# Gated attention block with routed and shared experts over sixteen sequences

A Trainium2 kernel in raw Bass, and a series of changes to it. Each change is traced through the code, then its result is given.

`turn_a(i)` merges instruction streams for several sequences: `pre(i + 2)` normalises x, projects it to q and k, rotates these, splits them into bf16 parts and stores them as stacks in DRAM, while `core(i)` finds row maxima for sequence `i + 1` and computes exponentials and attention around sequence `i`. `max_unit` multiplies into the `MX` banks and the vector engine reduces them; `max_end` then splits the maxima into three bf16 parts, transposes them in PSUM, copies them to `rmax_T` and stores them as extra rows of the q stack. `exp_loads` reloads the stacks, so the products of `exp_unit` in the `ST` banks already carry the maxima. `post`, `scatter`, the gate steps, the shared expert and the routed experts follow. All order comes from explicit semaphores and from the in-order queue of each engine; `Events` gives one semaphore a repeating list of named increments.

## The inputs

The reference program's inputs, by name, type and shape:

~~~text
L0_attn_x: float32 [16, 512, 128]
L0_attn_qkv_w: float32 [384, 128]
L0_attn_qkv_b: float32 [384]
L0_attn_proj_w: float32 [128, 128]
L0_attn_proj_b: float32 [128]
L0_ffn_router_w: float32 [160, 128]
L0_ffn_expert_bias: float32 [160]
L0_ffn_w_gate: float32 [160, 64, 128]
L0_ffn_w_down: float32 [160, 128, 64]
L0_ffn_w_gate_shared: float32 [64, 128]
L0_ffn_w_down_shared: float32 [128, 64]
L0_c: float32 [16, 128]
L0_wmod: float32 [128, 768]
~~~

## The kernel

This version passes the check below. Parts that the changes do not touch are left out, as marked.

~~~python
from contextlib import ExitStack
import concourse.bass as bass
import concourse.mybir as mybir
from concourse.alu_op_type import AluOpType as ALU
F32, BF16, I32, U32 = mybir.dt.float32, mybir.dt.bfloat16, mybir.dt.int32, mybir.dt.uint32
ACT = mybir.ActivationFunctionType
AX = mybir.AxisListType
P = 128
NB, S, D = 16, 512, 128
NT = S // P
H, HD = 16, 8
NE, TOPK, INTER = 160, 8, 64
NPAGE = NE + NB * S * TOPK // P
GRP = 4
NGRP = NPAGE // GRP
PCOL = -(-NPAGE // P)
SLOTS = 8
MAXROW = 48
Q_RUNS = ((0, (0, 0, 0)), (3, (1, 1)), (5, (2,)))
K_RUNS = ((0, (0, 1, 2)), (3, (0, 1)), (5, (0,)))
EPS = 1e-5
SCALE = 1.0 / HD ** 0.5
NEG = -3.0e38
WROW = INTER + D
TAKEN = float(2 ** 18)
TILES = 8
DEEP = 8
AHEAD = 4
SWITCH = 56
PUTS = 68
class Events:
    def __init__(self, sem, names):
        self.sem, self.names, self.k = sem, names, 0
    def done(self, ins, name):
        assert self.names[self.k % len(self.names)] == name, (name, self.names[self.k % len(self.names)])
        self.k += 1
        ins.then_inc(self.sem, 1)
    def wait(self, eng, name, n):
        wait(eng, self.sem, n * len(self.names) + self.names.index(name) + 1)
def wait(eng, sem, value):
    if value > 0:
        eng.wait_ge(sem, value)
def merge(*streams):
    timed = []
    for order, (steps, start, end, *lag) in enumerate(streams):
# ... lines 46 to 51 left out
def run(eng_name, eng, steps):
    for step in steps:
        if eng_name in step:
            step[eng_name](eng)
def build(nc, x, wts, brow, wexp, wds, const, constb, restb, out):
    with ExitStack() as ctx:
        def sb(name, shape, dt=F32):
            return ctx.enter_context(nc.sbuf_tensor(name, shape, dt))
        def sem(name):
            return ctx.enter_context(nc.semaphore(name))
        qd = nc.dram_tensor("q_stacks", (NB, 2, 64, 8 * S), BF16, kind="Internal").ap()
        kd = nc.dram_tensor("k_stacks", (NB, 2, 64, 8 * S), BF16, kind="Internal").ap()
        pages = nc.dram_tensor("pages", (NPAGE * P, D), F32, kind="Internal").ap()
        results = nc.dram_tensor("results", (NPAGE * P, D), F32, kind="Internal").ap()
        eb_d = nc.dram_tensor("eb_parts", (1, 3 * NE), BF16, kind="Internal").ap()
        ends_d = nc.dram_tensor("page_ends", (1, NB * NE), F32, kind="Internal").ap()
        table_d = nc.dram_tensor("page_table", (PCOL * P,), I32, kind="Internal").ap()
# ... lines 69 to 156 left out
        rows = sb("rows", [1, 2, 2, NE])
        filled = sb("filled", [1, NE], BF16)
        fill = sb("fill", [1, NE])
        total = sb("total", [1, NE])
        newp_i = sb("newp_i", [1, NE], I32)
        newp = sb("newp", [1, NE])
        endp = sb("endp", [1, 2, NE])
        curd = sb("curd", [1, NE])
        bank = [ctx.enter_context(nc.psum_tensor(f"bank{i}", [P, 512], F32)) for i in range(8)]
        MX, ST, PV, MA, MB = bank[0:2], bank[2:5], bank[5], bank[6], bank[7]
        s_const, s_x, s_zero, s_set, s_zfill, s_rest = (
            sem(n) for n in ("s_const", "s_x", "s_zero", "s_set", "s_zfill", "s_rest"))
        s_modd, s_modp, s_moda = sem("s_modd"), sem("s_modp"), sem("s_moda")
        s_eb, s_ebd = sem("s_eb"), sem("s_ebd")
        pre_d = Events(sem("pre_d"), ["stats", "aggr", "var", "xn", "q_a", "q_b", "q", "k_a", "k_b", "k"])
        pre_g = Events(sem("pre_g"), ["rstd", "q_rest", "q_3", "k_rest", "k_3"])
        pre_a = Events(sem("pre_a"), ["hT", "q_1", "q_2", "k_1", "v", "k_2"])
        pre_p = Events(sem("pre_p"), ["T", "q_a", "q_b", "k_a", "k_b", "v"])
        s_store = {"q": sem("s_store_q"), "k": sem("s_store_k")}
        s_mxp, s_mxd = sem("s_mxp"), sem("s_mxd")
        fin_d = Events(sem("fin_d"), ["m1", "rest", "m2", "m3"])
        s_finp, s_fina, s_mstore = sem("s_finp"), sem("s_fina"), sem("s_mstore")
        s_ldm = [sem(f"s_ldm{c}") for c in range(4)]
        s_lde = [sem(f"s_lde{c}") for c in range(4)]
        s_exp, s_exa = sem("s_exp"), sem("s_exa")
        s_pv, s_ov, s_ot, s_rd, s_on, s_vx = (sem(n) for n in ("s_pv", "s_ov", "s_ot", "s_rd", "s_on", "s_vx"))
        post_p = Events(sem("post_p"), ["onT", "proj", "attT", "h2T", "log0", "log1", "cnt", "bc", "z0", "z1", "h2"])
# ... lines 184 to 193 left out
        SETDONE = 7
# ... lines 195 to 197 left out
        def plain_rows(e, n):
            for w, d in enumerate((qd, kd)):
                e.dma_start(d[bass.ds(n, 1), :, MAXROW:64].rearrange("o a r (g t) -> (r g) (o a) t", t=S),
                            rest_rows[:, w:w + 1, :].broadcast_to([P, 2, S])).then_inc(s_rest, 16)
        setup = [
# ... lines 203 to 214 left out
            {"pool": lambda e: [
# ... lines 216 to 218 left out
             "dve": lambda e: [
# ... lines 220 to 226 left out
                e.memset(free_rows[:, :, :], 0.0).then_inc(s_set, 1)]},
            {"act": lambda e: [e.wait_ge(s_const, 96),
                               e.activation(sig_c[:, :], col["cT"], ACT.Exp, scale=-1.0).then_inc(s_moda, 1)]},
            {"dve": lambda e: [e.wait_ge(s_moda, 1),
                               e.tensor_scalar(sig_c[:, :], sig_c[:, :], 1.0, None, ALU.add).then_inc(s_modd, 1),
# ... lines 232 to 240 left out
            {"dve": lambda e: [
                e.wait_ge(s_modp, 1),
                e.tensor_copy(mod[:, :, :], MA[:, 0:6 * NB].rearrange("p (j n) -> p j n", n=NB)).then_inc(s_modd, 1),
                e.wait_ge(s_modd, 4),
                e.tensor_scalar(gsign[:, :, :], mod[:, 2::3, :], 0.0, 2.0, ALU.is_ge, ALU.mult).then_inc(s_modd, 1),
                e.tensor_scalar(gneg[:, :, :], mod[:, 2::3, :], -1.0, 0.25, ALU.mult, ALU.max).then_inc(s_modd, 1),
                e.wait_ge(s_modd, 6),
                e.tensor_tensor(gabs[:, :, :], mod[:, 2::3, :], gneg[:, :, :], ALU.max).then_inc(s_modd, 1),
                e.wait_ge(s_modd, 7),
                e.scalar_tensor_tensor(out=mod[:, 2::3, :], in0=gsign[:, :, :], scalar=-1.0, in1=gabs[:, :, :],
                                       op0=ALU.add, op1=ALU.mult).then_inc(s_modd, 1),
                e.tensor_scalar(mod[:, 1::3, :], mod[:, 1::3, :], 1.0, None, ALU.add).then_inc(s_modd, 1),
                e.tensor_scalar(bpv[:, :], MA[:, 6 * NB:6 * NB + 1], col["bp"], None, ALU.add).then_inc(s_modd, 1),
                e.wait_ge(s_modd, 10),
                e.tensor_scalar(ga_bp[:, :], mod[:, 2, :], bpv[:, 0:1], None, ALU.mult).then_inc(s_modd, 1),
# ... lines 256 to 268 left out
        MODDONE = 11
        def xtile(n, t):
            return xr[:, bass.ds(n * NT + t, 1), :].rearrange("p o d -> p (o d)")
        def seq(n):
            return xr[:, bass.ds(n * NT, NT), :]
        def mcol(j, n):
            return mod[:, j, bass.ds(n, 1)]
        def x_loads(first, last):
            return [{"sp": lambda e: e.dma_start(
                xr[:, first * NT:last * NT, :].rearrange("p (n t) d -> p n t d", t=NT),
                x[first:last].rearrange("n (t p) d -> p n t d", p=P)).then_inc(s_x, 16)}]
        ZG = 4
        Z0 = (NE // GRP + S * TOPK // P // GRP) // ZG
        ZN = S * TOPK // P // GRP // ZG
        def clear(e, z):
            dst = pages[bass.ds(z * (ZG * GRP * P), ZG * GRP * P), :].rearrange("(b p r) c -> p b (r c)", b=ZG, p=P)
            src = free_rows[:, :, :].rearrange("p (o r) c -> p o (r c)", o=1).broadcast_to([P, ZG, GRP * D])
            e.dma_start(dst, src).then_inc(s_zfill, 16)
        def first_clears():
            return [{"sp": lambda e, z=z: [e.wait_ge(s_set, SETDONE), clear(e, z)]} for z in range(Z0)]
        def clears(n):
            return [{"sp": lambda e, z=z: clear(e, n * ZN + (Z0 - ZN + z))} for z in range(ZN)]
        def pre(n):
# ... lines 292 to 313 left out
                    pre_g.wait(e, "rstd", n)
                    pre_p.wait(e, "T", n - 1)
                for t in (2 * half, 2 * half + 1):
                    last = e.tensor_scalar(xn[:, t, :], xtile(n, t), mv[:, t, 0:1], rstd[:, t:t + 1],
                                           ALU.subtract, ALU.mult)
                if half == 1:
                    pre_d.done(last, "xn")
            def tr(e):
                pre_d.wait(e, "xn", n)
                if n == 0:
                    e.wait_ge(s_const, 96)
                    e.wait_ge(s_modd, MODDONE)
                for t in range(NT):
                    last = e.transpose(MA[:, t * P:(t + 1) * P], xn[:, t, :], ident)
                pre_p.done(last, "T")
            def modulate(e):
                pre_p.wait(e, "T", n)
                pre_a.done(e.activation(hT[:, :], MA[:, :], ACT.Identity, bias=mcol(0, n), scale=mcol(1, n)), "hT")
            steps.append({"dve": lambda e: norm(e, 0)})
            steps.append({"dve": lambda e: norm(e, 1), "pe": tr, "act": modulate})
            stores = []
            for w, prev in (("q", None), ("k", "q")):
                def proj_a(e, w=w, prev=prev):
                    if prev is None:
                        pre_a.wait(e, "hT", n)
                    else:
                        pre_d.wait(e, prev + "_b", n)
                    pre_p.done(e.matmul(MA[:, :], col["w" + w], hT[:, :], start=True, stop=True), w + "_a")
                def rope_a(e, w=w):
                    pre_p.wait(e, w + "_a", n)
# ... lines 344 to 347 left out
                def proj_b(e, w=w):
                    pre_d.wait(e, w + "_a", n)
                    pre_p.done(e.matmul(MA[:, :], col["w" + w + "r"], hT[:, :], start=True, stop=True), w + "_b")
# ... lines 351 to 354 left out
                def turned(e, w=w):
                    pre_d.wait(e, w + "_b", n)
                    pre_g.wait(e, "k_rest" if w == "q" else "q_rest", n - 1 if w == "q" else n)
                    pre_d.done(e.tensor_tensor(full[:, :], rot_a[:, :], rot_b[:, :], ALU.add), w)
                def part1(e, w=w):
                    pre_d.wait(e, w, n)
                    wait(e, s_store[w], 16 * 6 * n)
                    pre_a.done(e.activation(part[w][:, 0, :], full[:, :], ACT.Identity), w + "_1")
                def rest1(e, w=w):
                    pre_a.wait(e, w + "_1", n)
                    pre_g.wait(e, "k_3" if w == "q" else "q_3", n - 1 if w == "q" else n)
                    pre_g.done(e.tensor_tensor(rest[:, :], full[:, :], part[w][:, 0, :], ALU.subtract),
                               w + "_rest")
                def part2(e, w=w):
                    pre_g.wait(e, w + "_rest", n)
                    pre_a.done(e.activation(part[w][:, 1, :], rest[:, :], ACT.Identity), w + "_2")
                def part3(e, w=w):
                    pre_a.wait(e, w + "_2", n)
                    pre_g.done(e.tensor_tensor(part[w][:, 2, :], rest[:, :], part[w][:, 1, :], ALU.subtract),
                               w + "_3")
                def store(e, w=w):
                    pre_g.wait(e, w + "_3", n)
                    stacks = (qd if w == "q" else kd)[bass.ds(n, 1)].rearrange("o a r (g t) -> (o a) r g t", t=S)
                    for first, parts in (Q_RUNS if w == "q" else K_RUNS):
                        m = len(parts)
                        for par in range(2):
                            dst = stacks[par, first * 8:(first + m) * 8].rearrange("(s r) g t -> (r g) s t", s=m)
                            src = part[w][par * 64:(par + 1) * 64, parts[0]:parts[0] + (1 if w == "q" else m), :]
                            e.dma_start(dst, src.broadcast_to([64, m, S]) if w == "q" and m > 1 else src) \
                             .then_inc(s_store[w], 16)
# ... lines 385 to 395 left out
            def v_keep(e):
                pre_p.wait(e, "v", n)
                pre_a.done(e.activation(vh[:, bass.ds(n, 1), :].rearrange("p o t -> p (o t)"), MA[:, :],
                                        ACT.Identity), "v")
# ... lines 400 to 402 left out
        UNITS = 10
        def unit_half(u, pieces):
            if u >= 8:
                return [(0,) + pieces[2][0], (1,) + pieces[2][1]]
            return [(u // 4,) + p for p in pieces[u % 4 // 2]]
        MAX_PIECES = (((3, 0),), ((2, 0), (0, 3 * P)), ((1, 0), (1, 2 * P)))
        EXP_PIECES = (((0, 0),), ((1, 0), (3, 3 * P)), ((2, 0), (2, 2 * P)))
        def max_loads(n, quads):
            def load(e, c):
                if c == 0:
                    wait(e, s_rest, 32 * (n + 1))
                for w in "qk":
                    wait(e, s_store[w], 16 * 6 * (n + 1))
                wait(e, s_mxp, n * 4 * UNITS + (c - 1) * UNITS)
                e.dma_start(qm[:, c % 2, :, :].rearrange("p h t -> p (h t)"), stack(qd, n, c)).then_inc(s_ldm[c], 16)
                e.dma_start(km[:, c % 2, :, :].rearrange("p h t -> p (h t)"), stack(kd, n, c)).then_inc(s_ldm[c], 16)
            return [{"sp": lambda e, c=c: load(e, c)} for c in quads]
        def max_unit(n, g):
            c, u = divmod(g, UNITS)
            par = 1 - u % 2
            rows_ = slice(64 * par, 64 * par + 64)
            pieces = unit_half(u, MAX_PIECES)
            def begin(e):
                if u == 0:
                    e.wait_ge(s_ldm[c], 32 * (n + 1))
                if g < 2:
                    wait(e, s_fina, n)
                else:
                    wait(e, s_mxd, n * 4 * UNITS + g - 1)
            def product(e, k):
                h, i, c0 = pieces[k]
                last = e.matmul(MX[g % 2][:, c0:c0 + (i + 1) * P], qm[rows_, c % 2, h, i * P:(i + 1) * P],
                                km[rows_, c % 2, h, 0:(i + 1) * P], start=True, stop=True, skip_group_check=True)
                if k == len(pieces) - 1:
                    last.then_inc(s_mxp, 1)
            def reduce(e):
                e.wait_ge(s_mxp, n * 4 * UNITS + g + 1)
                if g == 0:
                    fin_d.wait(e, "rest", n - 1)
                for h, i, c0 in pieces:
                    last = e.tensor_tensor_reduce(
                        out=masked[:, g % 2, c0:c0 + (i + 1) * P], in0=MX[g % 2][:, c0:c0 + (i + 1) * P],
                        in1=mask_w[:, S - (i + 1) * P:S], scale=1.0, scalar=NEG, op0=ALU.add, op1=ALU.max,
                        accum_out=rmax[:, par, 2 * c + h, i:i + 1])
                last.then_inc(s_mxd, 1)
            return begin, product, len(pieces), reduce
        def max_end(n):
            def split(e):
                flat = rmax[:, :, :, :].rearrange("p a h i -> p (a h i)")
                e.wait_ge(s_mxd, (n + 1) * 4 * UNITS)
                wait(e, s_finp, n)
                fin_d.done(e.tensor_scalar(rmax_part[:, 0, :], flat, -1.0, None, ALU.mult), "m1")
                fin_d.wait(e, "m1", n)
                fin_d.done(e.scalar_tensor_tensor(out=rmax_rest[:, :], in0=flat, scalar=-1.0,
                                                  in1=rmax_part[:, 0, :], op0=ALU.mult, op1=ALU.subtract), "rest")
                fin_d.wait(e, "rest", n)
                fin_d.done(e.tensor_copy(rmax_part[:, 1, :], rmax_rest[:, :]), "m2")
                fin_d.wait(e, "m2", n)
                fin_d.done(e.tensor_tensor(rmax_part[:, 2, :], rmax_rest[:, :], rmax_part[:, 1, :],
                                           ALU.subtract), "m3")
            mx_b = MX[0][:, :].bitcast(BF16)
            def turn(e):
                fin_d.wait(e, "m3", n)
                for j in range(3):
                    last = e.transpose(mx_b[0:64, j * P:(j + 1) * P], rmax_part[:, j, :], identb)
                last.then_inc(s_finp, 1)
            def keep(e):
                e.wait_ge(s_finp, n + 1)
                wait(e, s_mstore, 32 * n)
                e.activation(rmax_T[:, :], mx_b[0:64, 0:3 * P], ACT.Identity).then_inc(s_fina, 1)
            def store(e):
                wait(e, s_fina, n + 1)
                for par in range(2):
                    dst = qd[bass.ds(n, 1), par].rearrange("o r t -> (o r) t")[MAXROW:MAXROW + 3, :]
                    e.dma_start(dst.rearrange("r (g t) -> g r t", t=P),
                                rmax_T[32 * par:32 * par + 32, :].rearrange("g (r t) -> g r t", t=P)) \
                     .then_inc(s_mstore, 16)
            return split, turn, keep, store
        def stack(d, n, c):
            return d[bass.ds(n, 1)].rearrange("o a r t -> (o a r) t")[:, 2 * c * S:(2 * c + 2) * S]
        def exp_place(h, par, j):
            if j == 2:
                return 8 + par, 2 * P * h
            return (0 if j == 0 else 4) + 2 * h + par, 3 * P if j == 3 else 0
        def exp_loads(n, quads):
            def load(e, c):
                wait(e, s_mstore, 32 * (n + 1))
                wait(e, s_exp, n * 4 * UNITS + (c - 1) * UNITS)
                e.dma_start(qe[:, c % 2, :, :].rearrange("p h t -> p (h t)"), stack(qd, n, c)).then_inc(s_lde[c], 16)
                e.dma_start(ke[:, c % 2, :, :].rearrange("p h t -> p (h t)"), stack(kd, n, c)).then_inc(s_lde[c], 16)
            return [{"sp": lambda e, c=c: load(e, c)} for c in quads]
        def exp_unit(n, g):
            c, u = divmod(g, UNITS)
            par = u % 2
            rows_ = slice(64 * par, 64 * par + 64)
            pieces = unit_half(u, EXP_PIECES)
            prev = 3 if g >= 3 else g + 4 * UNITS - max(k for k in range(4 * UNITS) if k % 3 == g % 3)
            def begin(e):
                if u == 0:
                    e.wait_ge(s_lde[c], 32 * (n + 1))
                wait(e, s_exa, n * 4 * UNITS + g - prev + 1)
            def product(e, k):
                h, j, c0 = pieces[k]
                e.matmul(ST[g % 3][:, c0:c0 + S - j * P], ke[rows_, c % 2, h, j * P:(j + 1) * P],
                         qe[rows_, c % 2, h, j * P:S], start=(k == 0), stop=True, skip_group_check=True)
            def hide(e, pick, at):
                m, gap = len(pieces), pieces[-1][2]
                out_ = ST[g % 3][:, at:at + P // 2] if m == 1 else \
                    ST[g % 3][:, 0:2 * gap].rearrange("p (m q) -> p m q", m=2)[:, :, at:at + P // 2] if 2 * gap <= S else \
                    ST[g % 3][:, 0:S].rearrange("p (m q) -> p m q", q=P)[:, 0::3, at:at + P // 2]
                over = late[rows_, 0:P // 2]
                if m == 2:
                    over = over.rearrange("p (m q) -> p m q", m=1).broadcast_to([P // 2, 2, P // 2])
                return e.matmul(out_, pick[rows_, :], over, start=False, stop=True, skip_group_check=True)
            def step(e, k):
                if k < len(pieces):
                    product(e, k)
                elif k == len(pieces):
                    hide(e, pick_lo, 0)
                else:
                    hide(e, pick_hi, P // 2).then_inc(s_exp, 1)
            def expo(e):
                e.wait_ge(s_exp, n * 4 * UNITS + g + 1)
                if u == 0:
                    wait(e, s_pv, 4 * n + c - 1)
                slot = (c % 2) * UNITS + exp_place(pieces[0][0], par, pieces[0][1])[0]
                e.activation(prob[:, slot, :], ST[g % 3][:, :], ACT.Exp, scale=SCALE).then_inc(s_exa, 1)
            return begin, step, len(pieces) + 2, expo
        def pair(*units):
            def pe(e):
                for begin, product, _, _ in units:
                    begin(e)
                    product(e, 0)
                for k in range(1, 4):
                    for _, product, n, _ in units:
                        if k < n:
                            product(e, k)
            return pe
        def attend(q):
            n, c = divmod(q, 4)
            def vx(e):
                wait(e, s_pv, 4 * (n - 1) + c + 1)
                if n == 0:
                    e.wait_ge(s_zero, 2)
                pre_a.wait(e, "v", n)
                e.activation(v_ext[:, :, 4 * c:4 * c + 4, 0:HD],
                             vh[:, bass.ds(n, 1), :].rearrange("p o (t h d) -> p (o t) h d", t=NT, d=HD)
                             [:, :, 4 * c:4 * c + 4, :], ACT.Identity).then_inc(s_vx, 1)
            def product(e, j):
                e.wait_ge(s_exa, n * 4 * UNITS + c * UNITS + (6, 8, 10, 8)[j])
                if j == 0:
                    e.wait_ge(s_vx, 4 * n + c + 1)
                    wait(e, s_on, 4 * n + c)
                for g in range(4):
                    u, c0 = exp_place(g // 2, g % 2, j)
                    last = e.matmul(PV[32 * g:32 * g + 32, j * P:S], v_ext[:, j, 4 * c + g, :],
                                    prob[:, (c % 2) * UNITS + u, c0:c0 + S - j * P],
                                    start=(j == 0), stop=(j == 2), skip_group_check=True)
                if j == 2:
                    last.then_inc(s_pv, 1)
            def take(e):
                e.wait_ge(s_pv, 4 * n + c + 1)
                wait(e, s_ot, 4 * n + c - 1)
                e.activation(oT[:, c % 2, :], PV[:, :], ACT.Identity).then_inc(s_ov, 1)
            def turn(e):
                e.wait_ge(s_ov, 4 * n + c + 1)
                for t in range(NT):
                    last = e.transpose(PV[:, t * P:(t + 1) * P], oT[:, c % 2, t * P:(t + 1) * P], ident)
                last.then_inc(s_ot, 1)
            def norm(e):
                heads = PV[:, :].rearrange("p (t g d) -> p t g d", t=NT, g=4)
                e.wait_ge(s_ot, 4 * n + c + 1)
                wait(e, s_on, 4 * n + c)
                e.reciprocal(rden[:, :, :], heads[:, :, :, HD]).then_inc(s_rd, 1)
                e.wait_ge(s_rd, 4 * n + c + 1)
                if c == 0:
                    post_p.wait(e, "onT", n - 1)
                e.tensor_tensor(onorm[:, :, 32 * c:32 * c + 32].rearrange("p t (g d) -> p t g d", g=4),
                                heads[:, :, :, 0:HD],
                                rden[:, :, :].rearrange("p t (g o) -> p t g o", o=1)
                                .broadcast_to([P, NT, 4, HD]), ALU.mult).then_inc(s_on, 1)
            return [{"act": vx}] + [{"pe": lambda e, j=j: product(e, j)} for j in (0, 1, 3, 2)] \
                + [{"act": take}, {}, {"pe": turn, "dve": norm}]
        LAG = 0
        def core(i):
            nm = i + 1 if 0 <= i + 1 < NB else None
            steps = []
            todo_m = list(range(4 * UNITS)) if nm is not None else []
            todo_e = [(q, u) for q in range(4 * i - 1, 4 * i + 3) if 0 <= q < 4 * NB for u in range(UNITS)]
            alone = max(len(todo_m) - len(todo_e), 0)
            split, turn, keep, store = max_end(nm) if nm is not None else (None,) * 4
            while todo_m or todo_e:
                gm, ge = [], []
                if todo_m:
                    gm, todo_m = todo_m[:2], todo_m[2:]
                if todo_e and 4 * UNITS - len(todo_m) > alone:
                    ge, todo_e = todo_e[:2], todo_e[2:]
                behind = [attend(q - 1)[u - LAG:u - LAG + 2] if u >= LAG else []
                          for q, u in ge[:1] if q > 0]
                behind = behind[0] if behind else []
                if gm:
                    units = [max_unit(nm, g) for g in gm]
                    steps.append({"pe": pair(*units), "dve": lambda e, us=units: [u[3](e) for u in us]})
                    for g in gm:
                        if g in (UNITS + 1, 2 * UNITS + 1):
                            steps.extend(max_loads(nm, [g // UNITS + 1]))
                    if not todo_m:
                        steps.append({"dve": split})
                steps += behind[0:1]
                if ge:
                    units = [exp_unit(q // 4, q % 4 * UNITS + u) for q, u in ge]
                    steps.append({"pe": pair(*units), "act": lambda e, us=units: [u[3](e) for u in us]})
                steps += behind[1:2]
            if nm is not None:
                steps.append({"pe": turn, "act": keep, "sp": store})
            if i == NB:
                steps += attend(4 * NB - 1)
            return steps
        def scatter(e, n, t, k):
            if t == 0 and k == 0:
                post_d.wait(e, "pos_s", n)
                post_a.wait(e, "h2", n)
                wait(e, s_zfill, 16 * (Z0 + ZN * n))
            e.indirect_dma_start(
# ... lines 627 to 629 left out
        def over_rank(a):
            return a[:, :, :].rearrange("p t (k o) -> p t k o", o=1).broadcast_to([P, NT, TOPK, TOPK])
        def over_place(a):
            return a[:, :, :].rearrange("p t (o k) -> p t o k", o=1).broadcast_to([P, NT, TOPK, TOPK])
        def post(n):
            steps = []
            P_, A_, D_, G_ = post_p, post_a, post_d, post_g
# ... lines 637 to 642 left out
            def on_keep(e):
                P_.wait(e, "onT", n)
                D_.wait(e, "at1", n - 1)
                A_.done(e.activation(onT, MB[:, :], ACT.Identity), "onT")
            steps.append({"pe": on_turn, "act": on_keep})
            def proj(e):
                A_.wait(e, "onT", n)
                P_.done(e.matmul(MB[:, :], col["wp"], onT, start=True, stop=True), "proj")
            def gate(e):
                P_.wait(e, "proj", n)
                A_.done(e.activation(att, MB[:, :], ACT.Identity, bias=ga_bp[:, bass.ds(n, 1)],
                                     scale=mcol(2, n)), "att")
# ... lines 655 to 660 left out
            def residual(e):
                P_.wait(e, "attT", n)
                D_.done(e.tensor_tensor(seq(n), seq(n), MB[:, :].rearrange("p (t d) -> p t d", d=D), ALU.add), "x1")
# ... lines 664 to 674 left out
            def rs(e):
                D_.wait(e, "var", n)
                G_.done(e.tensor_tensor(rstd2[:, :], var2[:, :], mhalf[:, :], ALU.pow), "rstd")
            steps += [{"pe": att_turn, "dve": residual}, {"dve": measure, "pool": rs}, {}]
            def norm(e, half):
# ... lines 680 to 684 left out
                if half == 1:
                    D_.done(last, "xn")
            def turn(e):
                D_.wait(e, "xn", n)
                for t in range(NT):
                    last = e.transpose(MB[:, t * P:(t + 1) * P], xn2[:, t, :], ident)
                P_.done(last, "h2T")
# ... lines 692 to 699 left out
            for half in range(2):
                def route(e, half=half):
                    A_.wait(e, "h2T_keep" if half == 0 else "log0", n)
                    if n == 0 and half == 0:
                        e.wait_ge(s_ebd, 32)
# ... lines 705 to 739 left out
            def choose(e):
                D_.wait(e, "cut", n)
                P_.wait(e, "z1", n - 1)
                D_.done(e.tensor_scalar(chosen[:, :, :], logit_cut[:, :, :], NEG, None, ALU.is_equal), "chosen")
# ... lines 744 to 751 left out
            def sig(e):
                D_.wait(e, "v8", n)
                G_.wait(e, "hit", n - 1)
                A_.done(e.activation(sg[:, :, :], v8[:, :, :], ACT.Exp, scale=-1.0), "sig")
# ... lines 756 to 799 left out
            def spread(e):
                D_.wait(e, "filled", n)
                P_.done(e.matmul(MB[:, 0:2 * NE], ones_row[:, :], rows[:, now, :, :].rearrange("p a k -> p (a k)"),
                                 start=True, stop=True), "bc")
# ... lines 804 to 808 left out
            def ends_store(e):
                D_.wait(e, "endp", n)
                e.dma_start(ends_d[:, bass.ds(n * NE, NE)], endp[:, now, :]).then_inc(s_ends, 16)
# ... lines 812 to 857 left out
            def back_keep(e):
                P_.wait(e, "h2", n)
                wait(e, s_scat, 16 * NT * TOPK * n)
                A_.done(e.activation(h2[:, :, :], MB[:, :].rearrange("p (t d) -> p t d", d=D), ACT.Identity), "h2")
            steps.append({"pe": back, "act": back_keep})
            def keep(e):
                D_.wait(e, "pos1", n)
                wait(e, s_scat, 16 * NT * TOPK * n)
                D_.done(e.tensor_scalar(pos_s[:, :], pos8[:, :, :].rearrange("p t k -> p (t k)"), -TAKEN, None, ALU.add), "pos_s")
                D_.done(e.tensor_scalar(pos_all[:, bass.ds(n, 1), :].rearrange("p o k -> p (o k)"),
                                        pos8[:, :, :].rearrange("p t k -> p (t k)"), -TAKEN, None, ALU.add), "pos_all")
                D_.done(e.scalar_tensor_tensor(out=sg[:, :, :], in0=sg[:, :, :], scalar=2.5,
                    in1=sg_sum[:, :].rearrange("p (t o) -> p t o", o=1).broadcast_to([P, NT, TOPK]),
                    op0=ALU.mult, op1=ALU.mult), "wts")
                G_.wait(e, "hit", n - 1)
                G_.wait(e, "wts", n - 1)
                D_.wait(e, "at1", n)
                D_.done(e.tensor_tensor(hit[:, :, :, :], over_rank(j8), over_place(i8), ALU.is_equal), "same")
# ... lines 876 to 888 left out
        def scatters(n):
            return [{"pool": lambda e, t=t, k=k: scatter(e, n, t, k)} for t in range(NT) for k in range(TOPK)]
# ... lines 891 to 894 left out
        gb_half = [t[:, :, :, :].rearrange("p a h t -> p (a h t)").bitcast(F32).rearrange("p (n d) -> p n d", d=D)
                   for t in (qm, km)]
        def gb(n):
            return gb_half[n // 8][:, n % 8, :]
        def gate_step(q):
            def dg(e):
                if q == 0:
                    pre_p.wait(e, "v", NB - 1)
                    e.memset(ones_sq, 1.0).then_inc(s_gbd, 1)
                else:
                    e.wait_ge(s_gbp, q)
                for a in range(4):
                    last = e.tensor_scalar(diag4[:, a, :], ident, mod[:, 5, 4 * q + a:4 * q + a + 1], None, ALU.mult)
                last.then_inc(s_gbd, 1)
            def mm(e):
                if q == 0:
                    pre_a.wait(e, "v", NB - 1)
                else:
                    e.wait_ge(s_gba, q)
                e.wait_ge(s_gbd, q + 2)
                e.matmul(MA[:, :], ones_sq, hT[:, :], start=True, stop=True).then_inc(s_gbp, 1)
            def take(e):
                if q == 0:
                    e.wait_ge(s_mxp, NB * 4 * UNITS)
                e.wait_ge(s_gbp, q + 1)
                half, at = divmod(4 * q, 8)
                e.activation(gb_half[half][:, at:at + 4, :].rearrange("p a d -> p (a d)"), MA[:, :],
                             ACT.Identity).then_inc(s_gba, 1)
            return {"dve": dg, "pe": mm, "act": take}
        hs = [rot_a, rot_b]
        wds_g = [full[:, 0:D], full[:, D:2 * D]]
        SH_UP, SH_DOWN = bank[0:2], [bank[2:4], [bank[4], bank[6]]]
        def shared():
            up_steps, down_steps = [], []
            for m in range(NB // 2):
                b = m % 2
                def up(e, m=m, b=b):
                    if m == 0:
                        e.wait_ge(s_fina, NB)
                        e.wait_ge(s_gba, 4)
                    post_a.wait(e, "h2T_keep", 2 * m + 1)
                    wait(e, s_sha, m - 1)
                    for half in range(2):
                        last = e.matmul(SH_UP[b][64 * half:64 * half + 64, :], col["wgs"], vh[:, 2 * m + half, :],
                                        start=True, stop=True)
                    last.then_inc(s_shu, 1)
                def act(e, m=m, b=b):
                    e.wait_ge(s_shu, m + 1)
                    wait(e, s_shd, m - 1)
                    e.activation(hs[b][:, :], SH_UP[b][:, :], ACT.Silu).then_inc(s_sha, 1)
                def scale(e, m=m, b=b):
                    if m == 0:
                        e.wait_ge(s_gba, 4)
                    wait(e, s_shd, m - 1)
                    for half in range(2):
                        rows_ = slice(64 * half, 64 * half + 64)
                        last = e.tensor_tensor(wds_g[b][rows_, :], wds_sb[rows_, :], gb(2 * m + half)[rows_, :], ALU.mult)
                    last.then_inc(s_shw, 1)
                def down(e, m=m, b=b):
# ... lines 954 to 956 left out
                    for t in range(NT):
                        for half in range(2):
                            rows_ = slice(64 * half, 64 * half + 64)
                            last = e.matmul(SH_DOWN[b][half][:, t * D:(t + 1) * D], hs[b][rows_, t * P:(t + 1) * P],
                                            wds_g[b][rows_, :], start=True, stop=True)
                    last.then_inc(s_shd, 1)
                def add(e, m=m, b=b):
                    e.wait_ge(s_shd, m + 1)
                    for half in range(2):
                        e.tensor_tensor(seq(2 * m + half), seq(2 * m + half),
                                        SH_DOWN[b][half][:, :].rearrange("p (t d) -> p t d", d=D), ALU.add) \
                         .then_inc(s_shx, 1)
                up_steps.append({"pe": up, "act": act, "dve": scale})
                down_steps.append({"pe": down, "dve": add})
            return [up_steps[0]] + [st for m in range(1, NB // 2) for st in (up_steps[m], down_steps[m - 1])] \
                + [down_steps[-1]]
        HALF, SHARE = 17, 18
        def turn_a(i):
            streams = []
            if i >= -1:
                streams.append((core(i), 0.0, 0.98, 0.95))
            if 0 <= i < NB:
                streams.append((exp_loads(i, (0,)), 0.03, 0.03))
                streams.append((exp_loads(i, (1,)), 0.28, 0.28))
                streams.append((exp_loads(i, (2,)), 0.53, 0.53))
                streams.append((exp_loads(i, (3,)), 0.78, 0.78))
            if i <= 0:
                streams.append((first_clears()[(0, 1, 5)[i + 2]:(1, 5, Z0)[i + 2]], 0.2, 0.9))
                if i > -2:
                    streams.append((x_loads(2, 4) if i == -1 else x_loads(4, 9) + x_loads(9, NB), 0.1, 0.6))
            elif i < NB:
                streams.append((clears(i), 0.3, 0.7))
            if -2 < i < NB - 2:
                streams.append(([{"sp": lambda e: plain_rows(e, i + 2)}], 0.05, 0.05))
            if i < NB - 2:
                streams.append((pre(i + 2), 0.02, 0.90, 0.6))
                streams.append((max_loads(i + 2, (0, 1)), 0.93, 0.96))
            if i == NB - 1:
                streams.append(([gate_step(q) for q in range(4)], 0.05, 0.6))
            if 2 <= i <= NB:
                streams.append((post(i - 2)[HALF:], 0.0, 0.46, 0.6))
            if 1 <= i < NB:
                streams.append((post(i - 1)[:HALF], 0.53, 0.98, 0.6))
            if 3 <= i <= NB:
                streams.append((scatters(i - 3)[SHARE:], 0.0, 0.44))
            if 2 <= i < NB:
                streams.append((scatters(i - 2)[:SHARE], 0.54, 0.99))
            return merge(*streams)
        small = sb("small", [P, 4, PCOL])
        tab = part["q"][0:1, :, :].rearrange("p a t -> p (a t)").bitcast(I32)[:, 0:PCOL * P]
        table_i = sb("table_i", [P, PCOL], I32)
        arena = prob[:, :, :].rearrange("p a b -> p (a b)")
        ends_bc = arena[:, 0:NB * NE]
        ends_junk = arena[:, NB * NE:4 * NB * NE].bitcast(BF16).rearrange("p (c e) -> p c e", c=PCOL)
        w_in = arena[:, 0:DEEP * GRP * WROW].rearrange("p (g j w) -> p g j w", g=DEEP, j=GRP)
        x_in = arena[:, DEEP * GRP * WROW:DEEP * GRP * (WROW + D)].rearrange("p (g q c) -> p g q c", g=DEEP, q=GRP)
        x_T = [qe[:, i, :, :].rearrange("p h t -> p (h t)").bitcast(F32) for i in range(2)]
        h_g = [ke[:, 0, i, :].bitcast(F32) for i in range(2)]
        y_sb = v_ext[:, :, :, :].rearrange("p t h d -> p (t h d)").rearrange("p (g j d) -> p g j d", g=4, j=GRP)
        y8 = vh[:, :, :].rearrange("p n t -> p (n t)").rearrange("p (i k d) -> p i k d", i=TILES, k=TOPK)
# ... lines 1017 to 1021 left out
        LAST = NB - 1
# ... lines 1023 to 1056 left out
        TX, GT, YP = bank[0:2], bank[2:4], [bank[4:6], bank[6:8]]
        def b_rows(d, G):
            return d[bass.ds(G * GRP * P, GRP * P), :].rearrange("(p q) d -> p (q d)", q=GRP)
        def b_load(e, k):
# ... lines 1061 to 1064 left out
            for g in range(4):
                G = 4 * k + g
# ... lines 1067 to 1074 left out
        def rows_in(e, G):
            wait(e, s_T, G - DEEP + 1)
            e.dma_start(x_in[:, G % DEEP, :, :].rearrange("p q c -> p (q c)"), b_rows(pages, G)) \
             .then_inc(s_xl[G % DEEP], 16)
        def y_store(e, G):
            e.wait_ge(s_YD, G + 1)
            e.wait_ge(s_YA, G + 1)
            e.dma_start(b_rows(results, G), y_sb[:, G % 4, :, :].rearrange("p j d -> p (j d)")).then_inc(s_ys[G % 4], 16)
        def b_step(G):
            pe, dve, act = [], [], []
            def tr(e):
                e.wait_ge(s_xl[G % DEEP], 16 * (G // DEEP + 1))
                wait(e, s_XT, G - 1)
                for q in range(GRP):
                    last = e.transpose(TX[G % 2][:, :].rearrange("d (p q) -> d q p", q=GRP)[:, q, :],
                                       x_in[:, G % DEEP, q, :], ident)
                last.then_inc(s_T, 1)
            def xt(e):
# ... lines 1093 to 1096 left out
                else:
                    e.wait_ge(s_XT, G)
                    e.activation(x_T[G % 2], TX[G % 2][:, :], ACT.Identity).then_inc(s_XT, 1)
            def gate(e, G=G - 1):
                e.wait_ge(s_XT, G + 1)
# ... lines 1102 to 1109 left out
            def silu(e, G=G - 1):
                e.wait_ge(s_G, G + 1)
                wait(e, s_Y, G - 1)
                e.activation(h_g[G % 2], GT[G % 2][:, 0:2 * P], ACT.Silu).then_inc(s_H, 1)
# ... lines 1114 to 1123 left out
            def y_out(e, par, s_mine, G=G - 2):
# ... lines 1125 to 1130 left out
                else:
                    wait(e, s_mine, G)
                    e.activation(dst, src, ACT.Identity).then_inc(s_mine, 1)
            if 0 <= G - 2 < NGRP:
                pe.append(down)
# ... lines 1136 to 1239 left out
def kernel(L0_attn_x, L0_attn_qkv_w, L0_attn_qkv_b, L0_attn_proj_w, L0_attn_proj_b, L0_ffn_router_w,
# ... lines 1241 to 1265 left out
    const = np.concatenate([cos, sin, np.eye(P), np.tile(np.arange(NE), (P, 1)), page_no], axis=1).astype(np.float32)
    r, c = np.arange(P)[:, None], np.arange(P)[None, :]
    pick_lo = np.tile(np.eye(P // 2, P), (2, 1))
# ... lines 1269 to 1275 left out
    constb = np.concatenate([np.eye(P), (r < c) + TAKEN * (r == c), np.ones((P, P)), pick_lo, np.roll(pick_lo, P // 2, axis=1), np.tile(late, (2, 1)),
# ... lines 1277 to 1282 left out
    ins = [nc.dram_tensor(k, v.shape, mybir.dt.from_np(v.dtype), kind="ExternalInput").ap()
           for k, v in arrays.items()]
    out = nc.dram_tensor("out", (NB, S, D), F32, kind="ExternalOutput").ap()
# ... lines 1286 to 1288 left out
~~~

## The check

Each version is built for the chip and then run in the instruction-level simulator with its race detector on. The run must end, and the outputs must be finite and agree with the reference within bounds. A version can fail by a data race (a PSUM bank conflict among them), a semaphore race, a deadlock, NaN or inf, wrong values, a read of memory that it has not written, or a refusal by the build. The simulator fills memory that was never written with NaN and refuses most reads of bytes that still belong to an earlier tile.

## Change 1, to the kernel above

~~~diff
--- before.py
+++ after.py
@@ -320,6 +320,7 @@
                     pre_d.done(last, "xn")
             def tr(e):
                 pre_d.wait(e, "xn", n)
+                wait(e, s_fina, n - 1)
                 if n == 0:
                     e.wait_ge(s_const, 96)
                     e.wait_ge(s_modd, MODDONE)
@@ -425,10 +426,7 @@
             def begin(e):
                 if u == 0:
                     e.wait_ge(s_ldm[c], 32 * (n + 1))
-                if g < 2:
-                    wait(e, s_fina, n)
-                else:
-                    wait(e, s_mxd, n * 4 * UNITS + g - 1)
+                wait(e, s_mxd, n * 4 * UNITS + g - 1)
             def product(e, k):
                 h, i, c0 = pieces[k]
                 last = e.matmul(MX[g % 2][:, c0:c0 + (i + 1) * P], qm[rows_, c % 2, h, i * P:(i + 1) * P],
@@ -460,16 +458,17 @@
                 fin_d.wait(e, "m2", n)
                 fin_d.done(e.tensor_tensor(rmax_part[:, 2, :], rmax_rest[:, :], rmax_part[:, 1, :],
                                            ALU.subtract), "m3")
-            mx_b = MX[0][:, :].bitcast(BF16)
+            ma_b = MA[:, :].bitcast(BF16)
             def turn(e):
                 fin_d.wait(e, "m3", n)
+                pre_a.wait(e, "v", min(n + 1, NB - 1))
                 for j in range(3):
-                    last = e.transpose(mx_b[0:64, j * P:(j + 1) * P], rmax_part[:, j, :], identb)
+                    last = e.transpose(ma_b[0:64, j * P:(j + 1) * P], rmax_part[:, j, :], identb)
                 last.then_inc(s_finp, 1)
             def keep(e):
                 e.wait_ge(s_finp, n + 1)
                 wait(e, s_mstore, 32 * n)
-                e.activation(rmax_T[:, :], mx_b[0:64, 0:3 * P], ACT.Identity).then_inc(s_fina, 1)
+                e.activation(rmax_T[:, :], ma_b[0:64, 0:3 * P], ACT.Identity).then_inc(s_fina, 1)
             def store(e):
                 wait(e, s_fina, n + 1)
                 for par in range(2):
@@ -590,7 +589,7 @@
             todo_m = list(range(4 * UNITS)) if nm is not None else []
             todo_e = [(q, u) for q in range(4 * i - 1, 4 * i + 3) if 0 <= q < 4 * NB for u in range(UNITS)]
             alone = max(len(todo_m) - len(todo_e), 0)
-            split, turn, keep, store = max_end(nm) if nm is not None else (None,) * 4
+            split = max_end(nm)[0] if nm is not None else None
             while todo_m or todo_e:
                 gm, ge = [], []
                 if todo_m:
@@ -613,8 +612,6 @@
                     units = [exp_unit(q // 4, q % 4 * UNITS + u) for q, u in ge]
                     steps.append({"pe": pair(*units), "act": lambda e, us=units: [u[3](e) for u in us]})
                 steps += behind[1:2]
-            if nm is not None:
-                steps.append({"pe": turn, "act": keep, "sp": store})
             if i == NB:
                 steps += attend(4 * NB - 1)
             return steps
@@ -908,7 +905,7 @@
                 last.then_inc(s_gbd, 1)
             def mm(e):
                 if q == 0:
-                    pre_a.wait(e, "v", NB - 1)
+                    e.wait_ge(s_fina, NB)
                 else:
                     e.wait_ge(s_gba, q)
                 e.wait_ge(s_gbd, q + 2)
@@ -930,7 +927,7 @@
                 b = m % 2
                 def up(e, m=m, b=b):
                     if m == 0:
-                        e.wait_ge(s_fina, NB)
+                        e.wait_ge(s_mxd, NB * 4 * UNITS)
                         e.wait_ge(s_gba, 4)
                     post_a.wait(e, "h2T_keep", 2 * m + 1)
                     wait(e, s_sha, m - 1)
@@ -976,6 +973,8 @@
             if i >= -1:
                 streams.append((core(i), 0.0, 0.98, 0.95))
             if 0 <= i < NB:
+                _, end_turn, end_keep, end_store = max_end(i)
+                streams.append(([{"pe": end_turn, "act": end_keep, "sp": end_store}], 0.015, 0.015))
                 streams.append((exp_loads(i, (0,)), 0.03, 0.03))
                 streams.append((exp_loads(i, (1,)), 0.28, 0.28))
                 streams.append((exp_loads(i, (2,)), 0.53, 0.53))
@@ -989,8 +988,8 @@
             if -2 < i < NB - 2:
                 streams.append(([{"sp": lambda e: plain_rows(e, i + 2)}], 0.05, 0.05))
             if i < NB - 2:
-                streams.append((pre(i + 2), 0.02, 0.90, 0.6))
-                streams.append((max_loads(i + 2, (0, 1)), 0.93, 0.96))
+                streams.append((pre(i + 2), 0.02, 0.84, 0.6))
+                streams.append((max_loads(i + 2, (0, 1)), 0.87, 0.92))
             if i == NB - 1:
                 streams.append(([gate_step(q) for q in range(4)], 0.05, 0.6))
             if 2 <= i <= NB:
~~~

The change moves the transposes of the row maxima from `MX[0]` to `MA`, issues `turn`, `keep` and `store` early in the following turn instead of at the end of `core`, and adjusts the related waits and stream positions. Two things are to be checked: whether each use of `MA` starts only after its previous reader has finished, and whether `max_unit` reuses `MX` only after the earlier `reduce` has read it.

`turn` waits `pre_a.wait(e, "v", min(n + 1, NB - 1))`, so it writes `MA` after `v_keep` of sequence `n + 1` has read it. `keep` of `n` raises `s_fina` to `n + 1`, which is the value that `wait(e, s_fina, n - 1)` asks of `tr` for sequence `n + 2`. The end stream sits at 0.015 and `pre` starts at 0.02, so `end_turn` is queued ahead of the `tr` that needs it.

No `pre` lies between `keep` of 14 and `turn` of 15. There `exp_unit(14, 0)`, one turn earlier on the tensor engine, waited for `s_lde[0]`; its loads wait for `s_mstore` at 480, and that store waits for `s_fina` at 15. The first `mm` waits for 16. `MA` is ordered throughout.

`reduce` adds one to `s_mxd` per unit. Unit `g` reuses the bank of unit `g - 2`, whose reduction makes the count `n * 40 + g - 1`, the awaited value. Since 40 is even, `g = 0` waits for unit 38 of the previous sequence and `g = 1` for unit 39, the last users of their banks.

Verdict: it passes the check.

Result: the version passed the check.

## Change 2, on top of change 1

~~~diff
--- before.py
+++ after.py
@@ -163,7 +163,7 @@
         endp = sb("endp", [1, 2, NE])
         curd = sb("curd", [1, NE])
         bank = [ctx.enter_context(nc.psum_tensor(f"bank{i}", [P, 512], F32)) for i in range(8)]
-        MX, ST, PV, MA, MB = bank[0:2], bank[2:5], bank[5], bank[6], bank[7]
+        MX, ST, PV, MA, MB = bank[0:3], bank[3:5], bank[5], bank[6], bank[7]
         s_const, s_x, s_zero, s_set, s_zfill, s_rest = (
             sem(n) for n in ("s_const", "s_x", "s_zero", "s_set", "s_zfill", "s_rest"))
         s_modd, s_modp, s_moda = sem("s_modd"), sem("s_modp"), sem("s_moda")
@@ -423,23 +423,25 @@
             par = 1 - u % 2
             rows_ = slice(64 * par, 64 * par + 64)
             pieces = unit_half(u, MAX_PIECES)
+            prev = 3 if g >= 3 else g + 4 * UNITS - max(k for k in range(4 * UNITS) if k % 3 == g % 3)
             def begin(e):
                 if u == 0:
                     e.wait_ge(s_ldm[c], 32 * (n + 1))
-                wait(e, s_mxd, n * 4 * UNITS + g - 1)
+                wait(e, s_mxd, n * 4 * UNITS + g - prev + 1)
             def product(e, k):
                 h, i, c0 = pieces[k]
-                last = e.matmul(MX[g % 2][:, c0:c0 + (i + 1) * P], qm[rows_, c % 2, h, i * P:(i + 1) * P],
+                last = e.matmul(MX[g % 3][:, c0:c0 + (i + 1) * P], qm[rows_, c % 2, h, i * P:(i + 1) * P],
                                 km[rows_, c % 2, h, 0:(i + 1) * P], start=True, stop=True, skip_group_check=True)
                 if k == len(pieces) - 1:
                     last.then_inc(s_mxp, 1)
             def reduce(e):
+                wait(e, s_mxd, n * 4 * UNITS + g - 1)
                 e.wait_ge(s_mxp, n * 4 * UNITS + g + 1)
                 if g == 0:
                     fin_d.wait(e, "rest", n - 1)
                 for h, i, c0 in pieces:
                     last = e.tensor_tensor_reduce(
-                        out=masked[:, g % 2, c0:c0 + (i + 1) * P], in0=MX[g % 2][:, c0:c0 + (i + 1) * P],
+                        out=masked[:, g % 2, c0:c0 + (i + 1) * P], in0=MX[g % 3][:, c0:c0 + (i + 1) * P],
                         in1=mask_w[:, S - (i + 1) * P:S], scale=1.0, scalar=NEG, op0=ALU.add, op1=ALU.max,
                         accum_out=rmax[:, par, 2 * c + h, i:i + 1])
                 last.then_inc(s_mxd, 1)
@@ -495,20 +497,19 @@
             par = u % 2
             rows_ = slice(64 * par, 64 * par + 64)
             pieces = unit_half(u, EXP_PIECES)
-            prev = 3 if g >= 3 else g + 4 * UNITS - max(k for k in range(4 * UNITS) if k % 3 == g % 3)
             def begin(e):
                 if u == 0:
                     e.wait_ge(s_lde[c], 32 * (n + 1))
-                wait(e, s_exa, n * 4 * UNITS + g - prev + 1)
+                wait(e, s_exa, n * 4 * UNITS + g - 1)
             def product(e, k):
                 h, j, c0 = pieces[k]
-                e.matmul(ST[g % 3][:, c0:c0 + S - j * P], ke[rows_, c % 2, h, j * P:(j + 1) * P],
+                e.matmul(ST[g % 2][:, c0:c0 + S - j * P], ke[rows_, c % 2, h, j * P:(j + 1) * P],
                          qe[rows_, c % 2, h, j * P:S], start=(k == 0), stop=True, skip_group_check=True)
             def hide(e, pick, at):
                 m, gap = len(pieces), pieces[-1][2]
-                out_ = ST[g % 3][:, at:at + P // 2] if m == 1 else \
-                    ST[g % 3][:, 0:2 * gap].rearrange("p (m q) -> p m q", m=2)[:, :, at:at + P // 2] if 2 * gap <= S else \
-                    ST[g % 3][:, 0:S].rearrange("p (m q) -> p m q", q=P)[:, 0::3, at:at + P // 2]
+                out_ = ST[g % 2][:, at:at + P // 2] if m == 1 else \
+                    ST[g % 2][:, 0:2 * gap].rearrange("p (m q) -> p m q", m=2)[:, :, at:at + P // 2] if 2 * gap <= S else \
+                    ST[g % 2][:, 0:S].rearrange("p (m q) -> p m q", q=P)[:, 0::3, at:at + P // 2]
                 over = late[rows_, 0:P // 2]
                 if m == 2:
                     over = over.rearrange("p (m q) -> p m q", m=1).broadcast_to([P // 2, 2, P // 2])
@@ -525,7 +526,7 @@
                 if u == 0:
                     wait(e, s_pv, 4 * n + c - 1)
                 slot = (c % 2) * UNITS + exp_place(pieces[0][0], par, pieces[0][1])[0]
-                e.activation(prob[:, slot, :], ST[g % 3][:, :], ACT.Exp, scale=SCALE).then_inc(s_exa, 1)
+                e.activation(prob[:, slot, :], ST[g % 2][:, :], ACT.Exp, scale=SCALE).then_inc(s_exa, 1)
             return begin, step, len(pieces) + 2, expo
         def pair(*units):
             def pe(e):
~~~

The change gives the maximum units three PSUM banks and the exponent units two, moves the three-bank wait formula from `exp_unit` to `max_unit`, and adds a wait on `s_mxd` to `reduce`. Two things are to be checked: whether each `begin` waits for the last reader of the bank it reuses, including across sequences, and whether `reduce` rewrites a half of `masked` only after its earlier write has finished.

`s_mxd` rises once per unit, 40 per sequence. For `g >= 3` the wait is `n * 40 + g - 2`, which unit `g - 3` reaches, and that unit held bank `g % 3` before. For `g = 0` the last earlier unit of that bank is 39, `prev` is 1 and the wait is `n * 40`. For `g = 1` it is unit 37, `prev` is 4 and the wait `n * 40 - 2`. For `g = 2` it is unit 38, `prev` is 4 and the wait `n * 40 - 1`. Each value is the count that the earlier unit's `reduce` reaches.

The exponent units alternate over two banks and wait for `n * 40 + g - 1` on `s_exa`, which `expo` of unit `g - 2` reaches. As 40 is even, the parity carries across sequences. Every bank has been read before a later unit rewrites it.

`masked` still has two halves, chosen by `g % 2`, while the three-bank `begin` covers only unit `g - 3`. The added line in `reduce` waits for `n * 40 + g - 1`, the increment of unit `g - 2`. Pieces inside one unit occupy disjoint columns, so both halves are ordered.

Verdict: it passes the check.

Result: the version passed the check.

## Change 3, on top of change 1

~~~diff
--- before.py
+++ after.py
@@ -426,7 +426,10 @@
             def begin(e):
                 if u == 0:
                     e.wait_ge(s_ldm[c], 32 * (n + 1))
-                wait(e, s_mxd, n * 4 * UNITS + g - 1)
+                if g < 2:
+                    wait(e, s_fina, n)
+                else:
+                    wait(e, s_mxd, n * 4 * UNITS + g - 1)
             def product(e, k):
                 h, i, c0 = pieces[k]
                 last = e.matmul(MX[g % 2][:, c0:c0 + (i + 1) * P], qm[rows_, c % 2, h, i * P:(i + 1) * P],
~~~

The change makes the first two maximum units of each sequence wait on `s_fina` instead of `s_mxd` before they write `MX`. Two things are to be checked: whether `s_fina` reaching `n` implies that the previous sequence's reductions from `MX` have finished, and whether the `end_turn` that leads to that count stands ahead of this wait in the tensor engine's queue.

`s_fina` reaches `n` through `keep` of sequence `n - 1`. That waits for `s_finp`, raised by `turn`, which waits for `"m3"` from `split`, and `split` waits for `s_mxd` at `n * 40`. The count therefore does imply that all reductions of the previous sequence have read `MX`.

In `turn_a(0)`, `core(0)` starts at 0.0 and handles `nm = 1`. It has 40 maximum units and 30 exponent units, so `alone` is 10 and the first step is the pair of maximum units 0 and 1. The stream with `end_turn` of sequence 0 sits at 0.015, behind that pair on the tensor engine.

Now the circle closes. `begin` of unit 0 waits for `s_fina` at 1, and only `keep` of sequence 0 makes that first increment. This `keep` waits for `s_finp` at 1, which only `end_turn` of sequence 0 raises, and `end_turn` stands behind the waiting `begin` on the same in-order queue. The sequence before it escaped because `wait` emits nothing for the value 0. The vector engine then waits for `s_mxp` at 41, and no engine can advance.

Verdict: it deadlocks.

Result: the version deadlocked.

~~~text
DeadlockException: Deadlock detected!
simulate(): machine quiescent with 22 timeline(s) still parked — deadlock:
  core 0 I-10341: parked on DeviceAcquire { device: Engine { engine: PE, component: WAIT_STAGE }, role: OTHER, parts: DeviceParts { mask: 65535, mode: 0 } }
  core 0 I-10341: parked on SemWait { wait: SyncWait { sync_type: semaphore, id: 121, ant_name: Some("s_fina"), wait_mode: sem_ge_imm, wait_value: Some(1), wait_reg: None }, receive_overhead_ns: 29 }
  core 0 I-10343: parked on DeviceAcquire { device: Engine { engine: PE, component: WAIT_STAGE }, role: OTHER, parts: DeviceParts { mask: 65535, mode: 0 } }
  core 0 I-10345: parked on DeviceAcquire { device: Engine { engine: PE, component: WAIT_STAGE }, role: OTHER, parts: DeviceParts { mask: 65535, mode: 0 } }
[cut]
~~~

## Change 4, on top of change 2

~~~diff
--- before.py
+++ after.py
@@ -590,7 +590,7 @@
             todo_m = list(range(4 * UNITS)) if nm is not None else []
             todo_e = [(q, u) for q in range(4 * i - 1, 4 * i + 3) if 0 <= q < 4 * NB for u in range(UNITS)]
             alone = max(len(todo_m) - len(todo_e), 0)
-            split = max_end(nm)[0] if nm is not None else None
+            split, turn, keep, store = max_end(nm) if nm is not None else (None,) * 4
             while todo_m or todo_e:
                 gm, ge = [], []
                 if todo_m:
@@ -613,6 +613,8 @@
                     units = [exp_unit(q // 4, q % 4 * UNITS + u) for q, u in ge]
                     steps.append({"pe": pair(*units), "act": lambda e, us=units: [u[3](e) for u in us]})
                 steps += behind[1:2]
+            if nm is not None:
+                steps.append({"pe": turn, "act": keep, "sp": store})
             if i == NB:
                 steps += attend(4 * NB - 1)
             return steps
~~~

The change appends a step with `turn`, `keep` and `store` to the end of `core`, while the stream in `turn_a` that issues `end_turn`, `end_keep` and `end_store` stays. Two things are to be checked: whether `s_finp`, `s_fina` and `s_mstore` rise per sequence by the amounts their waits assume, and whether `keep` writes `rmax_T` only after earlier `store` transfers have read it.

Each sequence now gets `turn`, `keep` and `store` twice: at the end of `core(n - 1)` and again at 0.015 of `turn_a(n)`. Per sequence `s_finp` and `s_fina` rise by 2 and `s_mstore` by 64, while the waits assume 1, 1 and 32.

Take sequence 0. Both copies of `keep` run `e.wait_ge(s_finp, n + 1)`, that is 1, and the first `turn` alone meets both. `wait(e, s_mstore, 32 * n)` has the value 0 and emits nothing. Both activations write all of `rmax_T`. No semaphore wait orders the second write after the first one's completion, nor after the first `store` has read the buffer. This is an unordered write after write on `rmax_T`.

A second fault lies on `MA`: the second `turn` waits only for `"m3"` and `"v"`, both already met, so it may write while the first `keep` reads, which the Trainium skill's page "PSUM — Partial Sum Buffer" describes as a bank collision. That `turn` is queued behind the pair of maximum units opening `core(0)`, whereas the second `keep` has its wait already met.

Verdict: it fails with a data race.

Result: the version failed with a data race.

~~~text
RaceCondition: Single-core race (core 0)
WRITE(rmax_T) without proper synchronization with prior op WRITE(rmax_T) which is Activation instruction #14, but this WRITE is only synchronized with Activation instructions through #12.
Prior Instruction I-27607 : ACT Activation wait:S[s_finp]>=1 out=[dt.bfloat16@rmax_T_set:[[384, 64], [1, 384]]] in=[dt.bfloat16@bank6_set:[[1024, 64], [1, 384]], 0, 1, 0] func=ActivationFunctionType.Identity  update:S[s_fina]++1
Current Instruction I-27609 : ACT Activation wait:S[s_finp]>=1 out=[dt.bfloat16@rmax_T_set:[[384, 64], [1, 384]]] in=[dt.bfloat16@bank6_set:[[1024, 64], [1, 384]], 0, 1, 0] func=ActivationFunctionType.Identity  update:S[s_fina]++1
~~~

## Change 5, to the kernel above

~~~diff
--- before.py
+++ after.py
@@ -908,7 +908,7 @@
                 last.then_inc(s_gbd, 1)
             def mm(e):
                 if q == 0:
-                    pre_a.wait(e, "v", NB - 1)
+                    e.wait_ge(s_fina, NB)
                 else:
                     e.wait_ge(s_gba, q)
                 e.wait_ge(s_gbd, q + 2)
@@ -930,7 +930,7 @@
                 b = m % 2
                 def up(e, m=m, b=b):
                     if m == 0:
-                        e.wait_ge(s_fina, NB)
+                        e.wait_ge(s_mxd, NB * 4 * UNITS)
                         e.wait_ge(s_gba, 4)
                     post_a.wait(e, "h2T_keep", 2 * m + 1)
                     wait(e, s_sha, m - 1)
~~~

The change makes the first `mm` of `gate_step` wait on `s_fina` instead of the last `"v"` event, and the first `up` of `shared` wait on `s_mxd` instead of `s_fina`. Two things are to be checked: whether `s_fina` reaching `NB` implies that the last `v_keep` has read `MA`, and whether `up` writes `bank[0]` only after the last `keep` has read `MX[0]`.

`pre_a` counts six increments per sequence, with `"v"` fifth and `"k_2"` sixth. `part3` for k of sequence 15 waits for `"k_2"`, count 96, which cannot be reached without the 95th, from `v_keep`. `store` follows `"k_3"`, and `max_loads` waits for `s_store` at `16 * 6 * 16`. The maximum units wait for those loads, `split` for `s_mxd` at 640, `turn` for `"m3"` and `keep` for `s_finp` at 16. So `s_fina` at 16 comes after `v_keep` has read `MA`. `turn` of 15 is issued in `core(14)`, a turn ahead of `gate_step`, so the wait can be met.

`SH_UP[0]` is `bank[0]`, the `MX[0]` that `keep` reads through `mx_b`. `up` also waits for `s_gba` at 4. Each `take` waits for `s_gbp` at `q + 1`, and each later `mm` for `s_gba` at `q`, so the fourth `take` implies that the first `mm` ran, and that `mm` waited for `s_fina` at 16. The last `keep` has therefore read `bank[0]`. For `bank[1]`, `s_mxd` at 640 covers unit 39, its last reader.

Verdict: it passes the check.

Result: the version passed the check.
